# A change to a kernel

A Trainium2 kernel in raw Bass. Each change is traced through the code before it is run; then its result is given, and at the end why.

## The inputs

From the reference program:

~~~python
kernel_name = 'mk_recurrent_d2_jaxref_r8_b9d7a4'
~~~

The reference program's inputs, by name, type and shape:

~~~text
L0_attn_x: float32 [2, 1024, 256]
L0_attn_Wq: float32 [2048, 256]
L0_attn_Wk: float32 [512, 256]
L0_attn_Wv: float32 [512, 256]
L0_attn_Wo: float32 [256, 2048]
L0_ffn_gate_weight: float32 [8, 256]
L0_ffn_gate_up_weights: float32 [8, 352, 256]
L0_ffn_down_weights: float32 [8, 256, 176]
L0_ffn_shared_gate_up: float32 [704, 256]
L0_ffn_shared_down: float32 [256, 352]
L1_attn_W_in: float32 [8224, 256]
L1_attn_W_out: float32 [256, 2048]
L1_attn_gamma: float32 [2048]
L1_attn_beta: float32 [2048]
L1_attn_D: float32 [32, 64]
L1_ffn_wq_gate: int32 [704, 256]
L1_ffn_s_gate: float32 [704]
L1_ffn_wq_up: int32 [704, 256]
L1_ffn_s_up: float32 [704]
L1_ffn_wq_down: int32 [256, 704]
L1_ffn_s_down: float32 [256]
~~~

## The kernel

This version passes the check below. Parts that the changes do not touch are left out, as marked.

~~~python
from contextlib import ExitStack
import numpy as np
import concourse.bass as bass
from concourse import mybir
P = 128
F32 = mybir.dt.float32
F32R = mybir.dt.float32r
I32 = mybir.dt.int32
ALU = mybir.AluOpType
ACT = mybir.ActivationFunctionType
AX = mybir.AxisListType
B = 2
T = 1024
DM = 256
KT = DM // P
NC = T // P
HALF = 512
INNER = 2048
NT = INNER // P
KVH, REP = 4, 4
ROT = REP + 1
QKV = (REP + 2) * P
NE = 8
FE = 176
FG = 2 * FE
# ... lines 26 to 31 left out
LN_EPS = 1e-5
DEN_EPS = 1e-6
# ... lines 34 to 47 left out
class Event:
    def __init__(self, sem, credit):
        self.sem, self.credit = sem, credit
    def done(self, n):
        return n + 1 + self.credit
    def free(self, n, depth):
        return n + 1 + self.credit - depth
def build(nc, a):
    with ExitStack() as ctx:
        events = {}
        def event(name, owner, credit=16):
            e = Event(ctx.enter_context(nc.semaphore(name)), credit)
            events.setdefault(owner, []).append(e)
            return e
        def sem(name):
            return ctx.enter_context(nc.semaphore(name))
        def fixed(name, shape, dt=F32):
            return ctx.enter_context(nc.sbuf_tensor(name, shape, dt))
        x_res = fixed("x_res", [P, NC, DM])
        gate = fixed("gate", [P, NC, DM])
        xnT = [fixed(f"xnT_{s}", [P, KT, T], F32R) for s in ("hi", "lo")]
        ident4 = fixed("ident4", [P, HALF])
        causal = fixed("causal", [P, P])
        earlier = fixed("earlier", [P, NE * NE])
        w_out = fixed("w_out", [P, NT, DM])
        w_raw = fixed("w_raw", [P, KT * QKV])
        dn_raw = fixed("dn_raw", [P, 2, DT, DM])
        xn = fixed("xn", [P, 2, DM])
        router = [fixed(f"router_{s}", [P, KT, NE], F32R) for s in ("hi", "lo")]
        w_dec = [fixed(f"w_dec_{s}", [P, KT, P], F32R) for s in ("hi", "lo")]
        combine = fixed("combine", [P, 2 * G0, NC])
        combine_g = fixed("combine_g", [P, 2, 2, NC])
# ... lines 80 to 90 stand in the diff
        in_rs = fixed("in_rs", [P, 2, 1])
        gamma = fixed("gamma", [P, NT])
        beta = fixed("beta", [P, NT])
        def group():
            made = ExitStack()
            def shared(name, shape, dt=F32):
                return made.enter_context(nc.sbuf_tensor(name, shape, dt))
            return made, shared
        done, shared = group()
# ... lines 100 to 102 left out
        done, shared = group()
# ... lines 104 to 120 left out
        done, shared = group()
# ... lines 122 to 133 left out
        done, shared = group()
# ... lines 135 to 151 left out
        done, shared = group()
# ... lines 153 to 155 left out
        done, shared = group()
        yn = shared("yn", [P, 2, INNER])
        yT = shared("yT", [P, 2, NT, P])
        sg = shared("sg", [P, 2, DM])
        rin = shared("rin", [P, 2, NT])
        rin2 = shared("rin2", [P, 2, NT])
# ... lines 162 to 168 stand in the diff
        stored = sem("stored")
        phase_end = sem("phase_end")
        init_step, settled = sem("init_step"), sem("settled")
        own_dve, own_act, own_pool = sem("own_dve"), sem("own_act"), sem("own_pool")
        rin_step, rin_step2, s_prep = sem("den_step"), sem("inner_ln_step"), sem("dec_prep")
        w_split = event("w_split", "pool")
        w_hi = event("w_hi", "act")
        ln_stat, ln_var = event("ln_stat", "dve"), event("ln_var", "dve")
        ln_std, ln_rstd = event("ln_std", "act"), event("ln_rstd", "dve")
        ln_xn, ln_tr = event("ln_xn", "dve"), event("ln_tr", "pe")
        ln_hi, ln_lo = event("ln_hi", "act"), event("ln_lo", "dve")
        rt_logits, rt_dve, rt_exp = event("rt_logits", "pe"), event("rt_dve", "dve"), event("rt_exp", "act")
        gate_zero = event("gate_zero", "pool")
        f_wf = event("f_wf", "dve")
        f_gu, f_silu, f_hid = event("f_gu", "pe"), event("f_silu", "act"), event("f_hid", "dve")
        f_tr, f_hidT, f_dn, f_acc = event("f_tr", "pe"), event("f_hidT", "act"), event("f_dn", "pe"), event("f_acc", "dve")
        f_cg = event("f_cg", "dve")
        dn_made = event("dn_made", "dve")
# ... lines 187 to 190 left out
        a_sc, a_mt, a_up, a_st = event("a_sc", "pe"), event("a_mt", "dve"), event("a_up", "pe"), event("a_st", "dve")
        a_nd, a_out = event("a_nd", "pe"), event("a_out", "act")
        s_loga, s_dec = event("s_loga", "pe"), event("s_dec", "act")
        s_scan = event("s_scan", "dve")
        s_pb, s_pc, s_b, s_c = event("s_pb", "pe"), event("s_pc", "pe"), event("s_b", "act"), event("s_c", "act")
        s_cp, s_trb, s_btok = event("s_cp", "dve"), event("s_trb", "pe"), event("s_btok", "act")
# ... lines 197 to 203 stand in the diff
            for e in events[owner]:
                eng.sem_inc(e.sem, e.credit)
        def end_phase(eng, b, phase):
            eng.drain().then_inc(phase_end, 1)
            eng.wait_ge(phase_end, 4 * (b * PHASES + phase + 1))
            settle(eng)
        def settle(eng):
            eng.sem_inc(settled, 1)
        block = ctx.enter_context(nc.Block())
        @block.sync
        def _(sp):
            def weights(n, src, cols):
                sp.wait_ge(w_split.sem, w_split.done(n - 1))
                sp.dma_start(w_raw[:, 0:cols], src).then_inc(w_raw_in, 16)
            def down(slot, src):
                sp.dma_start(dn_raw[:, slot], src).then_inc(dn_in[slot], 16)
            def down_used(b, g):
                sp.wait_ge(f_dn.sem, f_dn.done((b * GRP + g) * NC + NC - 1))
            def phase_over(b, phase):
                sp.wait_ge(phase_end, 4 * (b * PHASES + phase + 1))
                settle(sp)
            sp.sem_inc(stored, 16)
# ... lines 226 to 238 stand in the diff
                    for k in range(2):
                        weights(split_ffn0(b, 2 * i + k), a["gu0"][bass.ds(2 * i + k, 1)].rearrange("g p c -> p (g c)"), KT * 2 * FG)
                        down_used(b, 2 * i + k - 2)
                        down(k, a["dn0"][bass.ds(2 * i + k, 1)].rearrange("g p (t c) -> p (g t) c", t=DT))
                weights(split_ffn0(b, G0 - 1), a["gu0"][G0 - 1], KT * 2 * FG)
                down_used(b, G0 - 3)
                down(0, a["dn0"][G0 - 1].rearrange("p (t c) -> p t c", t=DT))
                sp.dma_start(cos[:], a["cos"]).then_inc(tables_in, 16)
                sp.dma_start(sin[:], a["sin"]).then_inc(tables_in, 16)
                sp.dma_start(w_out[:], a["w_o"]).then_inc(w_out_in, 16)
                with sp.Fori(0, KVH) as i:
                    weights(split_qkv(b, i, 0), a["w_qkv"][bass.ds(i, 1)].rearrange("g p c -> p (g c)"), KT * QKV)
                for k in range(G1):
                    if k == 0:
                        weights(split_ffn1(b, 0), a["gu1"][0].bitcast(F32), KT * 2 * FG)
                        phase_over(b, 3)
                        sp.dma_start(w_out[:], a["w_out"]).then_inc(w_out_in, 16)
                        for g in range(G1):
                            sp.dma_start(s_gu[:, g, :], a["s_gu"][g:g + 1, :].broadcast_to([P, 2 * FG])).then_inc(scales_in, 16)
                        sp.dma_start(s_dn[:], a["s_dn"].broadcast_to([P, DM])).then_inc(scales_in, 16)
# ... lines 259 to 262 left out
                sp.wait_ge(s_dec.sem, s_dec.done(b))
                sp.dma_start(dec_dram, dec_t[:]).then_inc(dec_out, 16)
                sp.wait_ge(dec_out, 16 * (b + 1))
                settle(sp)
                with sp.Fori(0, HP // 2) as i:
                    for w in range(2):
                        h = 2 * i + w
                        n = b * HP + h
                        weights(split_ssm(b, h), a["w_in"][bass.ds(h, 1)].rearrange("g p c -> p (g c)"), KT * XZBC)
                        sp.wait_ge(s_out.sem, s_out.done((n - 2) * NC + NC - 1))
                        sp.dma_start(d_row[:, w, :], a["d_skip"][bass.ds(h, 1), :].broadcast_to([P, P])).then_inc(d_in[w], 16)
                        for hf in range(2):
# ... lines 275 to 283 stand in the diff
            def split_lo(n, lo, raw, hi):
# ... lines 285 to 290 stand in the diff
                split_lo(split_ffn0(b, 0), gu[0][1][:], raw, gu[0][0][:])
                end_phase(pool, b, 0)
                with pool.Fori(0, G0 // 2) as i:
# ... lines 294 to 303 left out
                def att_rotate(n, hf, r):
                    step, k = (2 * n + hf) * ROT + r, (hf * ROT + r) % 2
                    pool.wait_ge(a_mul.sem, a_mul.done(step))
                    nc.gpsimd.tensor_tensor(rb[:, k], ra[:, k], rb[:, k], ALU.add).then_inc(a_rot.sem, 1)
# ... lines 308 to 370 left out
        def _(pe):
            start(pe, "pe")
            def three_passes(out, left, right):
                steps = [(k, l, r) for k in range(KT) for l, r in SPLITS]
                for j, (k, l, r) in enumerate(steps):
                    mm = nc.tensor.matmul(out, left(l, k), right(r, k), start=(j == 0), stop=(j == len(steps) - 1))
                return mm
            def ln_transposes(n, s):
                pe.wait_ge(ln_xn.sem, ln_xn.done(n))
                pe.wait_ge(ln_lo.sem, ln_lo.free(n, 2))
                for k in range(KT):
                    mm = nc.tensor.transpose(ps[:, 6 + s, k * P:(k + 1) * P], xn[:, s, k * P:(k + 1) * P], ident4[:, 0:P])
                mm.then_inc(ln_tr.sem, 1)
            def ffn_group(b, g, slot, dn, raw_n, uses):
                def gate_up(c):
# ... lines 386 to 390 left out
                    for j in range(2):
                        mm = three_passes(ps[:, 2 * (c % 2) + j, 0:FG],
# ... lines 393 to 395 left out
                def turn(c):
                    n = (b * GRP + g) * NC + c
                    pe.wait_ge(f_hid.sem, f_hid.done(n))
                    pe.wait_ge(f_hidT.sem, f_hidT.free(n, 2))
                    for t in range(DT):
                        mm = nc.tensor.transpose(ps[:, 4 + c % 2, t * P:(t + 1) * P], hid[:, c % 2, t * P:(t + 1) * P], ident4[:, 0:P])
                    mm.then_inc(f_tr.sem, 1)
                def down(c):
                    n = (b * GRP + g) * NC + c
                    pe.wait_ge(f_hidT.sem, f_hidT.done(n))
                    pe.wait_ge(f_acc.sem, f_acc.free(n, 2))
                    for t in range(DT):
                        mm = nc.tensor.matmul(ps[:, 6 + c % 2, 0:DM], hidT[:, c % 2, t * P:(t + 1) * P], dn[:, slot, t, :],
                                              start=(t == 0), stop=(t == DT - 1))
                    mm.then_inc(f_dn.sem, 1)
                for c in range(NC + 2):
                    if c < NC:
                        gate_up(c)
                    if 1 <= c <= NC:
                        turn(c - 1)
                    if c >= 2:
# ... lines 417 to 445 stand in the diff
                                      lambda r, k: router[r][:, k, :])
                mm.then_inc(rt_logits.sem, 1)
                def loaded(slot, count):
                    return lambda: pe.wait_ge(dn_in[slot], 16 * count)
# ... lines 450 to 467 left out
                def v_turn(n, hf):
# ... lines 469 to 471 left out
                    for c in range(4):
                        mm = nc.tensor.transpose(ps[:, 7, c * P:(c + 1) * P], vT[:, c * P:(c + 1) * P], ident4[:, 0:P])
                    mm.then_inc(a_trv.sem, 1)
                def k_turn(n, hf):
# ... lines 476 to 478 left out
                    for c in range(4):
                        mm = nc.tensor.transpose(ps[:, 7, c * P:(c + 1) * P], kT[:, (4 * hf + c) * P:(4 * hf + c + 1) * P], ident4[:, 0:P])
# ... lines 481 to 506 left out
                def att_head(i, last):
                    n = b * KVH + i
                    for hf in range(2):
                        q_ahead, kv_ahead = not last or hf == 0, not last
                        nxt = (n + hf, i + hf, 1 - hf)
                        turn = (n + hf, 1 - hf)
# ... lines 513 to 547 left out
                with pe.Fori(0, KVH - 1) as i:
                    att_head(i, False)
                att_head(KVH - 1, True)
# ... lines 551 to 560 stand in the diff
                                      lambda r, k: xnT[r][:, k, hf * HALF:(hf + 1) * HALF])
                mm.then_inc(s_loga.sem, 1)
# ... lines 563 to 571 left out
                def project_b(u, w, hf):
                    pe.wait_ge(s_btok.sem, s_btok.done(u - 1))
                    three_passes(ps[:, 0, :], lambda l, k: w_in[w][l][:, k, 2 * P:3 * P],
                                 lambda r, k: xnT[r][:, k, hf * HALF:(hf + 1) * HALF]).then_inc(s_pb.sem, 1)
# ... lines 576 to 579 left out
                def b_turn(u, hf):
                    pe.wait_ge(s_b.sem, s_b.done(u))
                    for c in range(4):
                        mm = nc.tensor.transpose(ps[:, 0, c * P:(c + 1) * P], bT[:, (4 * hf + c) * P:(4 * hf + c + 1) * P], ident4[:, 0:P])
# ... lines 584 to 644 left out
                with pe.Fori(0, HP // 2 - 1) as i:
                    ssm_pairs(i, False)
                ssm_pairs(HP // 2 - 1, True)
# ... lines 648 to 664 stand in the diff
                                     ACT.Copy).then_inc(ln_hi.sem, 1)
            def ffn_group(b, g, slot, prep):
                for c in range(NC + 1):
                    if c < NC:
                        n = (b * GRP + g) * NC + c
                        act.wait_ge(f_gu.sem, f_gu.done(n))
                        act.wait_ge(f_hid.sem, f_hid.free(n, 2))
                        nc.scalar.activation(silu_g[:, c % 2], ps[:, 2 * (c % 2), 0:FG], ACT.Silu).then_inc(f_silu.sem, 1)
                    if c >= 1:
                        n = (b * GRP + g) * NC + c - 1
                        act.wait_ge(f_tr.sem, f_tr.done(n))
                        act.wait_ge(f_dn.sem, f_dn.free(n, 2))
                        nc.scalar.activation(hidT[:, (c - 1) % 2], ps[:, 4 + (c - 1) % 2, 0:DT * P], ACT.Copy).then_inc(f_hidT.sem, 1)
                    if c == 3:
                        prep()
# ... lines 680 to 716 stand in the diff
                        act.wait_ge(w_raw_in, 16 * (b * RAWS + g + 1))
                        act.wait_ge(f_gu.sem, f_gu.done((b * GRP + g - 2) * NC + NC - 1))
# ... lines 719 to 726 stand in the diff
                with act.Fori(0, G0 // 2) as i:
                    ffn_group(b, 2 * i, 0, prep0(2 * i + 1, 1))
                    ffn_group(b, 2 * i + 1, 1, prep0(2 * i + 2, 0))
                def qkv_hi(i, part):
                    if part == 0:
                        act.wait_ge(w_raw_in, 16 * (b * RAWS + G0 + i + 1))
# ... lines 733 to 741 left out
                def rope_act(n, hf, r):
                    step, k = (2 * n + hf) * ROT + r, (hf * ROT + r) % 2
# ... lines 744 to 805 left out
                v_copy(b * KVH, 1)
                with act.Fori(0, KVH - 1) as i:
# ... lines 808 to 814 stand in the diff
                act.wait_ge(own_act, b + 1)
                nc.scalar.activation(dec_t[:], dec_e[:], ACT.Exp, scale=-1.0).then_inc(s_dec.sem, 1)
# ... lines 817 to 821 left out
                def ssm_prep(h, w):
                    act.wait_ge(w_raw_in, 16 * (b * RAWS + G0 + KVH + G1 + h + 1))
# ... lines 824 to 877 left out
                btok_copy(u, 0)
                with act.Fori(0, HP // 2 - 1) as i:
# ... lines 880 to 917 stand in the diff
                        n = (b * GRP + g) * NC + c
                        if c == 0 and experts:
                            if slot is not None:
                                dve.wait_ge(f_hid.sem, f_hid.free(n, 1))
                            nc.vector.tensor_copy(combine_g[:, slot], combine[:, bass.ds(2 * g, 2), :]).then_inc(f_cg.sem, 1)
                            dve.wait_ge(f_cg.sem, f_cg.done(b * G0 + g))
                        dve.wait_ge(f_silu.sem, f_silu.done(n))
                        dve.wait_ge(f_tr.sem, f_tr.free(n, 2))
                        up = ps[:, 2 * (c % 2) + 1, :]
                        if experts:
                            for e in range(2):
                                ins = nc.vector.scalar_tensor_tensor(
                                    hid[:, c % 2, e * FE:(e + 1) * FE], up[:, e * FE:(e + 1) * FE], combine_g[:, slot, e, c:c + 1],
                                    silu_g[:, c % 2, e * FE:(e + 1) * FE], ALU.mult, ALU.mult)
                        else:
                            ins = nc.vector.tensor_tensor(hid[:, c % 2, 0:FG], up[:, 0:FG], silu_g[:, c % 2, :], ALU.mult)
                        ins.then_inc(f_hid.sem, 1)
                    if c >= 2:
                        n = (b * GRP + g) * NC + c - 2
                        dve.wait_ge(f_dn.sem, f_dn.done(n))
                        dve.wait_ge(f_acc.sem, f_acc.free(n, 8))
# ... lines 939 to 963 stand in the diff
                    ins.then_inc(rt_dve.sem, 1)
                    dve.wait_ge(rt_dve.sem, rt_dve.done(r0 + k))
                dve.wait_ge(rt_logits.sem, rt_logits.done(b))
                routed(0, nc.vector.tensor_copy(rt_l[:].rearrange("p c e -> p (c e)"), ps[:, 7, 0:NC * NE]))
                routed(1, nc.vector.tensor_reduce(rt_m[:], rt_l[:], AX.X, ALU.max))
                nc.vector.tensor_tensor(rt_l[:], rt_l[:], rt_m[:].unsqueeze(2).broadcast_to([P, NC, NE]), ALU.subtract).then_inc(rt_dve.sem, 1)
# ... lines 970 to 977 left out
                first = earlier[:].rearrange("p (e j) -> p e j", e=NE).unsqueeze(1).broadcast_to([P, NC, NE, NE])
# ... lines 979 to 1068 left out
                mask(b * KVH, 0)
                feature(b * KVH, 1, 0)
                with dve.Fori(0, KVH - 1) as i:
# ... lines 1072 to 1095 stand in the diff
                        if k == 0:
                            dve.wait_ge(scales_in, 48 * (b + 1))
                        dve.wait_ge(w_raw_in, 16 * (b * RAWS + G0 + KVH + k + 1))
                        dve.wait_ge(w_split.sem, w_split.done(split_ffn1(b, k) - 1))
                        for kk in range(KT):
                            ins = nc.vector.scalar_tensor_tensor(
                                gu_f[:, kk], w_raw[:, kk * 2 * FG:(kk + 1) * 2 * FG].bitcast(I32), ZERO_POINT,
                                s_gu[:, k], ALU.subtract, ALU.mult)
                        ins.then_inc(f_wf.sem, 1)
                        dve.wait_ge(dn_in[k], 16 * (b * (4 - k) + 4 - k))
                        nc.vector.scalar_tensor_tensor(dn_f[:, k], dn_raw[:, k].bitcast(I32), ZERO_POINT,
                                                       s_dn[:].unsqueeze(1).broadcast_to([P, DT, DM]), ALU.subtract, ALU.mult).then_inc(dn_made.sem, 1)
# ... lines 1108 to 1112 left out
                def decay_start(n, hf):
# ... lines 1114 to 1117 left out
                    for h in range(2):
                        q = slice(64 * h, 64 * h + 64)
                        ins = nc.vector.tensor_copy(dstart[q, toks].rearrange("p (c t) -> p c t", t=P)[:, :, 0],
# ... lines 1121 to 1210 left out
                decayed_scores(b * HP * NC, 0)
                with dve.Fori(0, HP // 2 - 1) as i:
# ... lines 1213 to 1241 stand in the diff
    def rows_to_k(w):
        return np.ascontiguousarray(w.T).reshape(-1, P, w.shape[0]).transpose(1, 0, 2)
# ... lines 1244 to 1274 left out
    g["ident4"] = np.tile(eye, (1, HALF // P))
# ... lines 1276 to 1293 left out
~~~

## The check

Each version is built for the chip and then run in the instruction-level simulator with its race detector on. The run must end, and the outputs must be finite and agree with the reference within bounds. A version can fail by a data race, a semaphore race, a deadlock, NaN or inf, wrong values, a read of memory that it has not written, or a refusal by the build. The simulator fills memory that was never written with NaN and refuses most reads of bytes that still belong to an earlier tile.

## Change 1, to the kernel above

~~~diff
--- before.py
+++ after.py
@@ -80,11 +80,11 @@
         den = fixed("den", [P, NC, KVH * REP])
         att_state = fixed("att_state", [P, 2, P + 1])
         ssm_state = fixed("ssm_state", [P, 2, P])
-        ln_eps = fixed("ln_eps", [P, 1])
-        ln_st = fixed("ln_st", [P, 2, 6])
-        ln_mv = fixed("ln_mv", [P, 2, 2])
-        ln_sd = fixed("ln_sd", [P, 2, 1])
-        ln_rs = fixed("ln_rs", [P, 2, 1])
+        ln_st = fixed("ln_st", [P, NC, 6])
+        ln_mv = fixed("ln_mv", [P, NC, 2])
+        ln_sd = fixed("ln_sd", [P, NC, 1])
+        ln_rs = fixed("ln_rs", [P, NC, 1])
+        eps = fixed("eps", [P, 1])
         in_st = fixed("in_st", [P, 2, 4 * 6])
         in_mv = fixed("in_mv", [P, 2, 2])
         in_sd = fixed("in_sd", [P, 2, 1])
@@ -162,7 +162,8 @@
         done.close()
         ps = ctx.enter_context(nc.psum_tensor("ps", [P, 8, 512], F32))
         dec_dram = nc.dram_tensor("dec_dram", (SH, T), F32, kind="Internal").ap()
-        consts_in, x_in, w_raw_in, tables_in = sem("consts_in"), sem("x_in"), sem("w_raw_in"), sem("tables_in")
+        consts_in, w_raw_in, tables_in = sem("consts_in"), sem("w_raw_in"), sem("tables_in")
+        x_in = [sem(f"x_in{j}") for j in range(NC // 2)]
         dn_in = [sem("dn_in0"), sem("dn_in1")]
         w_out_in, scales_in = sem("w_out_in"), sem("scales_in")
         dec_in, dec_out, d_in = [sem("dec_in0"), sem("dec_in1")], sem("dec_out"), [sem("d_in0"), sem("d_in1")]
@@ -197,7 +198,7 @@
         s_xz, s_xcopy, s_xw, s_xd = event("s_xz", "pe"), event("s_xcopy", "act"), event("s_xw", "dve"), event("s_xd", "pool")
         s_sc, s_mt, s_up, s_st = event("s_sc", "pe"), event("s_mt", "dve"), event("s_up", "pe"), event("s_st", "dve")
         s_y, s_yg, s_out = event("s_y", "pe"), event("s_yg", "dve"), event("s_out", "pool")
-        o_stat, o_std = event("o_stat", "dve"), event("o_std", "act")
+        o_var, o_std, o_rstd = event("o_var", "dve"), event("o_std", "act"), event("o_rstd", "dve")
         o_yn, o_tr, o_yT = event("o_yn", "dve"), event("o_tr", "pe"), event("o_yT", "act")
         o_mm, o_sg, o_res = event("o_mm", "pe"), event("o_sg", "dve"), event("o_res", "dve")
         def start(eng, owner):
@@ -226,13 +227,14 @@
             for dst, src in ((ident4, a["ident4"]), (causal, a["causal"]), (earlier, a["earlier"]),
                              (gamma, a["gamma"]), (beta, a["beta"])):
                 sp.dma_start(dst[:], src).then_inc(consts_in, 16)
-            sp.dma_start(x_res[:, 0, :], a["router"]).then_inc(consts_in, 16)
-            sp.dma_start(x_res[:, 1, :], a["w_dec"]).then_inc(consts_in, 16)
-            sp.wait_ge(init_step, 2)
+            sp.dma_start(gate[:, 0, :], a["router"]).then_inc(consts_in, 16)
+            sp.dma_start(gate[:, 1, :], a["w_dec"]).then_inc(consts_in, 16)
             with sp.Fori(0, B) as b:
-                sp.wait_ge(stored, 16 * (b + 1))
+                sp.wait_ge(stored, 16 * (NC // 2) * b + 16)
                 settle(sp)
-                sp.dma_start(x_res[:], a["x"][bass.ds(b, 1)].rearrange("b (c p) d -> p (b c) d", p=P)).then_inc(x_in, 16)
+                for j in range(NC // 2):
+                    sp.dma_start(x_res[:, 2 * j:2 * j + 2, :],
+                                 a["x"][bass.ds(b, 1), 2 * j * P:(2 * j + 2) * P].rearrange("b (c p) d -> p (b c) d", p=P)).then_inc(x_in[j], 16)
                 sp.wait_ge(dn_made.sem, dn_made.done(b * G1 - 1))
                 settle(sp)
                 with sp.Fori(0, G0 // 2) as i:
@@ -275,9 +277,12 @@
                             toks = slice(hf * HALF, (hf + 1) * HALF)
                             sp.wait_ge(s_scan.sem, s_scan.done(2 * n + hf - 2))
                             sp.dma_start(dec[:, :, toks], dec_dram[bass.ds(2 * h, 2), toks].partition_broadcast(P)).then_inc(dec_in[hf], 16)
-                phase_over(b, 6)
-                sp.dma_start(a["out"][bass.ds(b, 1)].rearrange("b (c p) d -> p (b c) d", p=P), x_res[:]).then_inc(stored, 16)
-            sp.wait_ge(stored, 16 * (B + 1))
+                for j in range(NC // 2):
+                    sp.wait_ge(o_res.sem, o_res.done((b * 2 + 1) * NC + 2 * j + 1))
+                    settle(sp)
+                    sp.dma_start(a["out"][bass.ds(b, 1), 2 * j * P:(2 * j + 2) * P].rearrange("b (c p) d -> p (b c) d", p=P),
+                                 x_res[:, 2 * j:2 * j + 2, :]).then_inc(stored, 16)
+            sp.wait_ge(stored, 16 * (NC // 2) * B + 16)
         @block.gpsimd
         def _(pool):
             start(pool, "pool")
@@ -285,6 +290,7 @@
                 pool.wait_ge(w_hi.sem, w_hi.done(n))
                 nc.gpsimd.tensor_tensor(lo, raw, hi, ALU.subtract).then_inc(w_split.sem, 1)
             with pool.Fori(0, B) as b:
+                pool.wait_ge(init_step, 2)
                 nc.gpsimd.memset(gate[:], 0.0)
                 nc.gpsimd.memset(hid[:, :, FG:DT * P], 0.0).then_inc(gate_zero.sem, 1)
                 raw = w_raw[:, 0:KT * 2 * FG].rearrange("p (k c) -> p k c", k=KT)
@@ -417,29 +423,42 @@
                         if c == 2:
                             uses()
                         down(c - 2)
-            def out_proj(b, layer, extra):
-                with pe.Fori(0, NC // 2) as j:
+            def out_proj(b, layer):
+                def turn(c, s):
+                    n = (b * 2 + layer) * NC + c
+                    for q in range(4):
+                        pe.wait_ge(o_yn.sem, o_yn.done(4 * n + q))
+                        pe.wait_ge(o_yT.sem, o_yT.done(4 * n + q - 4))
+                        for t in range(4):
+                            mm = nc.tensor.transpose(ps[:, q, t * P:(t + 1) * P], yn[:, s, (4 * q + t) * P:(4 * q + t + 1) * P], ident4[:, 0:P])
+                        mm.then_inc(o_tr.sem, 1)
+                def project(c, s):
+                    n = (b * 2 + layer) * NC + c
+                    pe.wait_ge(o_yT.sem, o_yT.done(4 * n + 3))
+                    pe.wait_ge(o_sg.sem, o_sg.done(n - 2))
+                    for t in range(NT):
+                        mm = nc.tensor.matmul(ps[:, 4 + s, 0:DM], yT[:, s, t, :], w_out[:, t, :], start=(t == 0), stop=(t == NT - 1))
+                    mm.then_inc(o_mm.sem, 1)
+                def step(c, s, first=False, last=False):
+                    if not last:
+                        turn(c + 1, 1 - s)
+                    project(c, s)
+                    if layer == 0 and not first:
+                        ln_transposes((b * 2 + 1) * NC + c - 1, 1 - s)
+                turn(0, 0)
+                step(0, 0, first=True)
+                step(1, 1)
+                with pe.Fori(1, NC // 2 - 1) as j:
                     for s in range(2):
-                        n = (b * 2 + layer) * NC + 2 * j + s
-                        for q in range(4):
-                            pe.wait_ge(o_yn.sem, o_yn.done(4 * n + q))
-                            pe.wait_ge(o_yT.sem, o_yT.free(4 * n + q, 4))
-                            for t in range(4):
-                                mm = nc.tensor.transpose(ps[:, q, t * P:(t + 1) * P], yn[:, s, (4 * q + t) * P:(4 * q + t + 1) * P], ident4[:, 0:P])
-                            mm.then_inc(o_tr.sem, 1)
-                    for s in range(2):
-                        n = (b * 2 + layer) * NC + 2 * j + s
-                        pe.wait_ge(o_yT.sem, o_yT.done(4 * n + 3))
-                        pe.wait_ge(o_sg.sem, o_sg.free(n, 2))
-                        for t in range(NT):
-                            mm = nc.tensor.matmul(ps[:, 4 + s, 0:DM], yT[:, s, t, :], w_out[:, t, :], start=(t == 0), stop=(t == NT - 1))
-                        mm.then_inc(o_mm.sem, 1)
-                    extra(j)
+                        step(2 * j + s, s)
+                step(NC - 2, 0)
+                step(NC - 1, 1, last=True)
+                if layer == 0:
+                    ln_transposes((b * 2 + 1) * NC + NC - 1, 1)
             pe.wait_ge(consts_in, 16 * CONSTS)
             with pe.Fori(0, B) as b:
-                with pe.Fori(0, NC // 2) as j:
-                    for s in range(2):
-                        ln_transposes(b * 2 * NC + 2 * j + s, s)
+                for c in range(NC):
+                    ln_transposes(b * 2 * NC + c, c % 2)
                 end_phase(pe, b, 0)
                 for c in range(NC):
                     mm = three_passes(ps[:, 7, c * NE:(c + 1) * NE], lambda l, k: xnT[l][:, k, c * P:(c + 1) * P],
@@ -551,10 +570,7 @@
                 end_phase(pe, b, 2)
                 pe.wait_ge(w_out_in, 16 * (2 * b + 1))
                 settle(pe)
-                def next_ln(j):
-                    for s in range(2):
-                        ln_transposes((b * 2 + 1) * NC + 2 * j + s, s)
-                out_proj(b, 0, next_ln)
+                out_proj(b, 0)
                 end_phase(pe, b, 3)
                 for hf in range(2):
                     mm = three_passes(ps[:, hf, :], lambda l, k: w_dec[l][:, k, :],
@@ -648,17 +664,16 @@
                 end_phase(pe, b, 5)
                 pe.wait_ge(w_out_in, 16 * (2 * b + 2))
                 settle(pe)
-                out_proj(b, 1, lambda j: None)
+                out_proj(b, 1)
                 end_phase(pe, b, 6)
         @block.scalar
         def _(act):
             start(act, "act")
             def split_hi(n, hi, raw):
                 nc.scalar.activation(hi, raw, ACT.Copy).then_inc(w_hi.sem, 1)
-            def ln_std_of(n, s):
+            def ln_std_of(n, slot):
                 act.wait_ge(ln_var.sem, ln_var.done(n))
-                act.wait_ge(ln_rstd.sem, ln_rstd.free(n, 2))
-                nc.scalar.activation(ln_sd[:, s, :], ln_mv[:, s, 1:2], ACT.Sqrt, bias=ln_eps[:, 0:1]).then_inc(ln_std.sem, 1)
+                nc.scalar.activation(ln_sd[:, slot, :], ln_mv[:, slot, 1:2], ACT.Sqrt, bias=eps[:, 0:1]).then_inc(ln_std.sem, 1)
             def ln_hi_of(n, c, s):
                 act.wait_ge(ln_tr.sem, ln_tr.done(n))
                 nc.scalar.activation(xnT[0][:, :, bass.ds(c * P, P)], ps[:, 6 + s, 0:DM].rearrange("p (k c) -> p k c", k=KT),
@@ -680,37 +695,58 @@
             def gate_silu(b, g):
                 act.wait_ge(f_acc.sem, f_acc.done((b * GRP + g) * NC + NC - 1))
                 nc.scalar.activation(gate[:], gate[:], ACT.Silu)
-            def out_proj(b, layer, extra):
-                with act.Fori(0, NC // 2) as j:
-                    if layer == 1:
-                        for s in range(2):
-                            n = b * NC + 2 * j + s
-                            act.wait_ge(o_stat.sem, o_stat.done(n))
-                            nc.scalar.activation(in_sd[:, s, :], in_mv[:, s, 1:2], ACT.Sqrt, bias=ln_eps[:, 0:1]).then_inc(o_std.sem, 1)
+            def out_proj(b, layer):
+                def inner_std(c, s):
+                    act.wait_ge(o_var.sem, o_var.done(b * NC + c))
+                    nc.scalar.activation(in_sd[:, s, :], in_mv[:, s, 1:2], ACT.Sqrt, bias=eps[:, 0:1]).then_inc(o_std.sem, 1)
+                def turned(c, s, between):
+                    n = (b * 2 + layer) * NC + c
+                    act.wait_ge(o_mm.sem, o_mm.done(n - 2))
+                    for q in range(4):
+                        if q == 2:
+                            between()
+                        act.wait_ge(o_tr.sem, o_tr.done(4 * n + q))
+                        if layer == 0:
+                            nc.scalar.activation(yT[:, s, 4 * q:4 * q + 4, :].rearrange("p t c -> p (t c)"), ps[:, q, :],
+                                                 ACT.Copy).then_inc(o_yT.sem, 1)
+                            continue
+                        for t in range(4):
+                            k = 4 * q + t
+                            ins = nc.scalar.activation(yT[:, s, k, :], ps[:, q, t * P:(t + 1) * P], ACT.Identity,
+                                                       bias=beta[:, k:k + 1], scale=gamma[:, k:k + 1])
+                        ins.then_inc(o_yT.sem, 1)
+                def step(c, s, first=False, roots_left=True, last=False):
+                    n1 = (b * 2 + 1) * NC + c - 1
+                    def root():
+                        if layer == 1 and roots_left:
+                            inner_std(c + 2, s)
+                        if layer == 0 and not first:
+                            ln_std_of(n1, 1 - s)
+                    if last:
+                        root()
+                    else:
+                        turned(c + 1, 1 - s, root)
+                    if layer == 0 and not first:
+                        ln_hi_of(n1, c - 1, 1 - s)
+                if layer == 1:
+                    inner_std(0, 0)
+                    turned(0, 0, lambda: inner_std(1, 1))
+                else:
+                    turned(0, 0, lambda: None)
+                step(0, 0, first=True)
+                step(1, 1)
+                with act.Fori(1, NC // 2 - 1) as j:
                     for s in range(2):
-                        n = (b * 2 + layer) * NC + 2 * j + s
-                        act.wait_ge(o_mm.sem, o_mm.free(n, 2))
-                        for q in range(4):
-                            act.wait_ge(o_tr.sem, o_tr.done(4 * n + q))
-                            if layer == 0:
-                                nc.scalar.activation(yT[:, s, 4 * q:4 * q + 4, :].rearrange("p t c -> p (t c)"), ps[:, q, :],
-                                                     ACT.Copy).then_inc(o_yT.sem, 1)
-                                continue
-                            for t in range(4):
-                                k = 4 * q + t
-                                ins = nc.scalar.activation(yT[:, s, k, :], ps[:, q, t * P:(t + 1) * P], ACT.Identity,
-                                                           bias=beta[:, k:k + 1], scale=gamma[:, k:k + 1])
-                            ins.then_inc(o_yT.sem, 1)
-                    extra(j)
+                        step(2 * j + s, s)
+                step(NC - 2, 0, roots_left=False)
+                step(NC - 1, 1, roots_left=False, last=True)
+                if layer == 0:
+                    ln_std_of((b * 2 + 1) * NC + NC - 1, 1)
+                    ln_hi_of((b * 2 + 1) * NC + NC - 1, NC - 1, 1)
             act.wait_ge(consts_in, 16 * CONSTS)
-            nc.scalar.activation(router[0][:].rearrange("p k c -> p (k c)"), x_res[:, 0, 0:KT * NE], ACT.Copy)
-            nc.scalar.activation(w_dec[0][:].rearrange("p k c -> p (k c)"), x_res[:, 1, :], ACT.Copy).then_inc(init_step, 1)
+            nc.scalar.activation(router[0][:].rearrange("p k c -> p (k c)"), gate[:, 0, 0:KT * NE], ACT.Copy)
+            nc.scalar.activation(w_dec[0][:].rearrange("p k c -> p (k c)"), gate[:, 1, :], ACT.Copy).then_inc(init_step, 1)
             with act.Fori(0, B) as b:
-                def ln_pair(j, base):
-                    for s in range(2):
-                        ln_std_of(base + 2 * j + s, s)
-                    for s in range(2):
-                        ln_hi_of(base + 2 * j + s, 2 * j + s, s)
                 raw = w_raw[:, 0:KT * 2 * FG].rearrange("p (k c) -> p k c", k=KT)
                 def prep0(g, slot):
                     def do():
@@ -719,8 +755,10 @@
                         split_hi(0, gu[slot][0][:], raw)
                     return do
                 prep0(0, 0)()
-                with act.Fori(0, NC // 2) as j:
-                    ln_pair(j, b * 2 * NC)
+                for c in range(NC):
+                    ln_std_of(b * 2 * NC + c, c)
+                for c in range(NC):
+                    ln_hi_of(b * 2 * NC + c, c, c % 2)
                 end_phase(act, b, 0)
                 act.wait_ge(rt_dve.sem, rt_dve.done(b * 9 + 2))
                 nc.scalar.activation(rt_l[:], rt_l[:], ACT.Exp).then_inc(rt_exp.sem, 1)
@@ -808,7 +846,7 @@
                     att_head(i, False)
                 att_head(KVH - 1, True)
                 end_phase(act, b, 2)
-                out_proj(b, 0, lambda j: ln_pair(j, (b * 2 + 1) * NC))
+                out_proj(b, 0)
                 end_phase(act, b, 3)
                 act.wait_ge(s_loga.sem, s_loga.done(b))
                 nc.scalar.activation(dec_e[:].rearrange("p (h c) -> p h c", h=2), ps[0:SH, 0:2, :], ACT.Exp).then_inc(own_act, 1)
@@ -880,38 +918,34 @@
                     ssm_pairs(i, False)
                 ssm_pairs(HP // 2 - 1, True)
                 end_phase(act, b, 5)
-                out_proj(b, 1, lambda j: None)
+                out_proj(b, 1)
                 end_phase(act, b, 6)
         @block.vector
         def _(dve):
             start(dve, "dve")
-            def ln_stats(n, c, s):
-                dve.wait_ge(ln_rstd.sem, ln_rstd.free(n, 2))
+            def chunk(t, c):
+                return t[:, bass.ds(c, 1), :].rearrange("p a d -> p (a d)")
+            def ln_stats(n, c, slot, before):
+                dve.wait_ge(ln_var.sem, ln_var.done(before))
                 settle(dve)
-                nc.vector.bn_stats(ln_st[:, s, :], x_res[:, bass.ds(c, 1), :].rearrange("p a d -> p (a d)")).then_inc(ln_stat.sem, 1)
+                nc.vector.bn_stats(ln_st[:, slot, :], chunk(x_res, c)).then_inc(ln_stat.sem, 1)
+            def ln_variance(n, slot, before):
                 dve.wait_ge(ln_stat.sem, ln_stat.done(n))
-                dve.wait_ge(ln_xn.sem, ln_xn.free(n, 2))
+                dve.wait_ge(ln_xn.sem, ln_xn.done(before))
                 settle(dve)
-                nc.vector.bn_aggr(ln_mv[:, s, :], ln_st[:, s, :]).then_inc(ln_var.sem, 1)
-            def ln_norm(n, c, s):
+                nc.vector.bn_aggr(ln_mv[:, slot, :], ln_st[:, slot, :]).then_inc(ln_var.sem, 1)
+            def ln_root(n, slot):
                 dve.wait_ge(ln_std.sem, ln_std.done(n))
-                nc.vector.reciprocal(ln_rs[:, s, :], ln_sd[:, s, :]).then_inc(ln_rstd.sem, 1)
+                nc.vector.reciprocal(ln_rs[:, slot, :], ln_sd[:, slot, :]).then_inc(ln_rstd.sem, 1)
+            def ln_norm(n, c, slot, s):
                 dve.wait_ge(ln_rstd.sem, ln_rstd.done(n))
-                dve.wait_ge(ln_var.sem, ln_var.done(n))
-                dve.wait_ge(ln_tr.sem, ln_tr.free(n, 2))
-                nc.vector.tensor_scalar(xn[:, s, :], x_res[:, bass.ds(c, 1), :].rearrange("p a d -> p (a d)"),
-                                        ln_mv[:, s, 0:1], ln_rs[:, s, :], ALU.subtract, ALU.mult).then_inc(ln_xn.sem, 1)
+                dve.wait_ge(ln_tr.sem, ln_tr.done(n - 2))
+                nc.vector.tensor_scalar(xn[:, s, :], chunk(x_res, c), ln_mv[:, slot, 0:1], ln_rs[:, slot, :],
+                                        ALU.subtract, ALU.mult).then_inc(ln_xn.sem, 1)
             def ln_low(n, c, s):
                 dve.wait_ge(ln_hi.sem, ln_hi.done(n))
                 nc.vector.tensor_tensor(xnT[1][:, :, bass.ds(c * P, P)], ps[:, 6 + s, 0:DM].rearrange("p (k c) -> p k c", k=KT),
                                         xnT[0][:, :, bass.ds(c * P, P)], ALU.subtract).then_inc(ln_lo.sem, 1)
-            def ln_pair(j, base):
-                for s in range(2):
-                    ln_stats(base + 2 * j + s, 2 * j + s, s)
-                for s in range(2):
-                    ln_norm(base + 2 * j + s, 2 * j + s, s)
-                for s in range(2):
-                    ln_low(base + 2 * j + s, 2 * j + s, s)
             def ffn_group(b, g, slot, experts, prep):
                 for c in range(NC + 2):
                     if c < NC:
@@ -939,25 +973,60 @@
                         nc.vector.tensor_tensor(gate[:, c - 2, :], ps[:, 6 + c % 2, 0:DM], gate[:, c - 2, :], ALU.add).then_inc(f_acc.sem, 1)
                     if c == 3:
                         prep()
-            def add_gated(n, c, s):
-                dve.wait_ge(o_mm.sem, o_mm.done(n))
-                dve.wait_ge(o_res.sem, o_res.free(n, 2))
-                nc.vector.tensor_tensor(sg[:, s], ps[:, 4 + s, 0:DM], gate[:, bass.ds(c, 1), :].rearrange("p a d -> p (a d)"), ALU.mult).then_inc(o_sg.sem, 1)
-                dve.wait_ge(o_sg.sem, o_sg.done(n))
-                xc = x_res[:, bass.ds(c, 1), :].rearrange("p a d -> p (a d)")
-                nc.vector.tensor_tensor(xc, sg[:, s], xc, ALU.add).then_inc(o_res.sem, 1)
-            nc.vector.memset(ln_eps[:], LN_EPS)
+            def out_proj(b, layer, normalise):
+                def add_gated(c, s):
+                    n = (b * 2 + layer) * NC + c
+                    dve.wait_ge(o_mm.sem, o_mm.done(n))
+                    dve.wait_ge(o_res.sem, o_res.done(n - 2))
+                    nc.vector.tensor_tensor(sg[:, s], ps[:, 4 + s, 0:DM], chunk(gate, c), ALU.mult).then_inc(o_sg.sem, 1)
+                    dve.wait_ge(o_sg.sem, o_sg.done(n))
+                    nc.vector.tensor_tensor(chunk(x_res, c), sg[:, s], chunk(x_res, c), ALU.add).then_inc(o_res.sem, 1)
+                def step(c, s, first=False, last=False):
+                    n1 = (b * 2 + 1) * NC + c
+                    if not last:
+                        normalise(c + 2, s)
+                    add_gated(c, s)
+                    if layer == 0:
+                        dve.wait_ge(o_res.sem, o_res.done(b * 2 * NC + c))
+                        ln_stats(n1, c, s, n1 - 2)
+                        ln_variance(n1, s, n1 - 2)
+                        if not first:
+                            ln_low(n1 - 1, c - 1, 1 - s)
+                        ln_root(n1, s)
+                        ln_norm(n1, c, s, s)
+                for c in range(2):
+                    normalise(c, c)
+                step(0, 0, first=True)
+                step(1, 1)
+                with dve.Fori(1, NC // 2 - 1) as j:
+                    for s in range(2):
+                        step(2 * j + s, s)
+                step(NC - 2, 0, last=True)
+                step(NC - 1, 1, last=True)
+                if layer == 0:
+                    ln_low((b * 2 + 1) * NC + NC - 1, NC - 1, 1)
+            nc.vector.memset(eps[:], LN_EPS)
             nc.vector.memset(att_state[:], 0.0)
             nc.vector.memset(ssm_state[:], 0.0)
             nc.vector.memset(combine[:, NE:2 * G0, :], 1.0)
             dve.wait_ge(init_step, 1)
-            nc.vector.tensor_tensor(router[1][:].rearrange("p k c -> p (k c)"), x_res[:, 0, 0:KT * NE], router[0][:].rearrange("p k c -> p (k c)"), ALU.subtract)
-            nc.vector.tensor_tensor(w_dec[1][:].rearrange("p k c -> p (k c)"), x_res[:, 1, :], w_dec[0][:].rearrange("p k c -> p (k c)"), ALU.subtract).then_inc(init_step, 1)
+            nc.vector.tensor_tensor(router[1][:].rearrange("p k c -> p (k c)"), gate[:, 0, 0:KT * NE], router[0][:].rearrange("p k c -> p (k c)"), ALU.subtract)
+            nc.vector.tensor_tensor(w_dec[1][:].rearrange("p k c -> p (k c)"), gate[:, 1, :], w_dec[0][:].rearrange("p k c -> p (k c)"), ALU.subtract).then_inc(init_step, 1)
             with dve.Fori(0, B) as b:
-                dve.wait_ge(x_in, 16 * (b + 1))
-                settle(dve)
-                with dve.Fori(0, NC // 2) as j:
-                    ln_pair(j, b * 2 * NC)
+                n0 = b * 2 * NC
+                for c in range(NC):
+                    if c % 2 == 0:
+                        dve.wait_ge(x_in[c // 2], 16 * (b + 1))
+                    ln_stats(n0 + c, c, c, n0 - 1)
+                    if c > 0:
+                        ln_variance(n0 + c - 1, c - 1, n0 - 1)
+                ln_variance(n0 + NC - 1, NC - 1, n0 - 1)
+                for c in range(NC):
+                    ln_root(n0 + c, c)
+                    ln_norm(n0 + c, c, c, c % 2)
+                    if c > 0:
+                        ln_low(n0 + c - 1, c - 1, 1 - c % 2)
+                ln_low(n0 + NC - 1, NC - 1, 1)
                 end_phase(dve, b, 0)
                 r0 = b * 9
                 def routed(k, ins):
@@ -1072,24 +1141,19 @@
                     att_head(i, False)
                 att_head(KVH - 1, True)
                 end_phase(dve, b, 2)
-                with dve.Fori(0, NC // 2) as j:
-                    for s in range(2):
-                        c = 2 * j + s
-                        n = b * 2 * NC + c
-                        dve.wait_ge(o_yn.sem, o_yn.free(4 * n, 8) + 3)
-                        nc.vector.tensor_scalar(rin[:, s, :], den[:, bass.ds(c, 1), :].rearrange("p a d -> p (a d)"), DEN_EPS, None, ALU.add).then_inc(rin_step, 1)
-                        dve.wait_ge(rin_step, 2 * (b * NC + c) + 1)
-                        nc.vector.reciprocal(rin2[:, s, :], rin[:, s, :]).then_inc(rin_step, 1)
-                        dve.wait_ge(rin_step, 2 * (b * NC + c) + 2)
-                        for q in range(4):
-                            dve.wait_ge(o_tr.sem, o_tr.free(4 * n + q, 8))
-                            nc.vector.tensor_tensor(yn[:, s, q * HALF:(q + 1) * HALF].rearrange("p (h e) -> p h e", e=P),
-                                                    y[:, bass.ds(c, 1), q * HALF:(q + 1) * HALF].rearrange("p a (h e) -> p (a h) e", e=P),
-                                                    rin2[:, s, 4 * q:4 * q + 4].unsqueeze(2).broadcast_to([P, 4, P]), ALU.mult).then_inc(o_yn.sem, 1)
-                    for s in range(2):
-                        add_gated(b * 2 * NC + 2 * j + s, 2 * j + s, s)
-                    dve.wait_ge(o_res.sem, o_res.done(b * 2 * NC + 2 * j + 1))
-                    ln_pair(j, (b * 2 + 1) * NC)
+                def divided(c, s):
+                    n = b * 2 * NC + c
+                    dve.wait_ge(o_yn.sem, o_yn.done(4 * n - 5))
+                    nc.vector.tensor_scalar(rin[:, s, :], chunk(den, c), DEN_EPS, None, ALU.add).then_inc(rin_step, 1)
+                    dve.wait_ge(rin_step, 2 * (b * NC + c) + 1)
+                    nc.vector.reciprocal(rin2[:, s, :], rin[:, s, :]).then_inc(rin_step, 1)
+                    dve.wait_ge(rin_step, 2 * (b * NC + c) + 2)
+                    dve.wait_ge(o_tr.sem, o_tr.done(4 * n - 5))
+                    for q in range(4):
+                        nc.vector.tensor_tensor(yn[:, s, q * HALF:(q + 1) * HALF].rearrange("p (h e) -> p h e", e=P),
+                                                chunk(y, c)[:, q * HALF:(q + 1) * HALF].rearrange("p (h e) -> p h e", e=P),
+                                                rin2[:, s, 4 * q:4 * q + 4].unsqueeze(2).broadcast_to([P, 4, P]), ALU.mult).then_inc(o_yn.sem, 1)
+                out_proj(b, 0, divided)
                 end_phase(dve, b, 3)
                 def dequant(k):
                     def do():
@@ -1213,29 +1277,25 @@
                     ssm_pairs(i, False)
                 ssm_pairs(HP // 2 - 1, True)
                 end_phase(dve, b, 5)
-                with dve.Fori(0, NC // 2) as j:
-                    for s in range(2):
-                        c = 2 * j + s
-                        n = b * NC + c
-                        n4 = 4 * ((b * 2 + 1) * NC + c)
-                        yc = y[:, bass.ds(c, 1), :].rearrange("p a d -> p (a d)")
-                        dve.wait_ge(o_yn.sem, o_yn.free(n4, 8) + 3)
-                        settle(dve)
-                        for q in range(4):
-                            ins = nc.vector.bn_stats(in_st[:, s, 6 * q:6 * q + 6], yc[:, q * HALF:(q + 1) * HALF])
-                        ins.then_inc(rin_step2, 1)
-                        dve.wait_ge(rin_step2, 2 * n + 1)
-                        settle(dve)
-                        nc.vector.bn_aggr(in_mv[:, s, :], in_st[:, s, :]).then_inc(o_stat.sem, 1)
-                        dve.wait_ge(o_std.sem, o_std.done(n))
-                        nc.vector.reciprocal(in_rs[:, s, :], in_sd[:, s, :]).then_inc(rin_step2, 1)
-                        dve.wait_ge(rin_step2, 2 * n + 2)
-                        for q in range(4):
-                            dve.wait_ge(o_tr.sem, o_tr.free(n4 + q, 8))
-                            nc.vector.tensor_scalar(yn[:, s, q * HALF:(q + 1) * HALF], yc[:, q * HALF:(q + 1) * HALF],
-                                                    in_mv[:, s, 0:1], in_rs[:, s, :], ALU.subtract, ALU.mult).then_inc(o_yn.sem, 1)
-                    for s in range(2):
-                        add_gated((b * 2 + 1) * NC + 2 * j + s, 2 * j + s, s)
+                def normalised(c, s):
+                    n = b * NC + c
+                    n4 = 4 * ((b * 2 + 1) * NC + c)
+                    dve.wait_ge(o_yn.sem, o_yn.done(n4 - 5))
+                    settle(dve)
+                    for q in range(4):
+                        ins = nc.vector.bn_stats(in_st[:, s, 6 * q:6 * q + 6], chunk(y, c)[:, q * HALF:(q + 1) * HALF])
+                    ins.then_inc(rin_step2, 1)
+                    dve.wait_ge(rin_step2, n + 1)
+                    settle(dve)
+                    nc.vector.bn_aggr(in_mv[:, s, :], in_st[:, s, :]).then_inc(o_var.sem, 1)
+                    dve.wait_ge(o_std.sem, o_std.done(n))
+                    nc.vector.reciprocal(in_rs[:, s, :], in_sd[:, s, :]).then_inc(o_rstd.sem, 1)
+                    dve.wait_ge(o_rstd.sem, o_rstd.done(n))
+                    dve.wait_ge(o_tr.sem, o_tr.done(n4 - 5))
+                    for q in range(4):
+                        nc.vector.tensor_scalar(yn[:, s, q * HALF:(q + 1) * HALF], chunk(y, c)[:, q * HALF:(q + 1) * HALF],
+                                                in_mv[:, s, 0:1], in_rs[:, s, :], ALU.subtract, ALU.mult).then_inc(o_yn.sem, 1)
+                out_proj(b, 1, normalised)
                 end_phase(dve, b, 6)
 def launch_arrays(inputs):
     f = {k: np.asarray(v) for k, v in inputs.items()}
~~~

### Trace

1. Hunks in order.
 - Tensors: `ln_st`, `ln_mv`, `ln_sd`, `ln_rs` grow from 2 to NC=8 slots; `ln_eps` becomes `eps`.
 - Semaphores: `x_in` becomes four; `o_stat` becomes `o_var` plus `o_rstd`.
 - SP: staging moves from `x_res` to `gate`; x loads and output stores go in four pairs; the phase 6 wait goes; `stored` counts 64 per batch.
 - Pool: `wait_ge(init_step, 2)` before the memset of `gate`.
 - PE: `out_proj` becomes a software pipeline over banks 0-3, 4+s, 6+s; the first LN is unrolled.
 - ACT: the same pipeline with `inner_std`, `turned`, `step`; the `ln_rstd` wait is dropped.
 - DVE: LN split into stats, variance, root, norm, low; `out_proj(b, layer, normalise)`; `divided` and `normalised`.

2. Credits. `done(n)` = n+17 and `free(n,d)` = n+17-d, so `done(n - 2)` equals `free(n,2)`. `free(4n,8)+3` = 4n+12 = `done(4n-5)`. The new `o_tr.done(4n-5)` equals the old wait for q=3, so it is stricter for q=0..2. Negative indices are met by the 16 credits.

3. Staging. Can the memset of `gate` overtake the readers? ACT copies `gate[:, 0, ...]` and `gate[:, 1, :]` and increments `init_step`; DVE waits for 1, reads both, increments to 2. Pool then writes. The Trainium skill's ScalarE and VectorE queues are strict FIFO (PSUM page), so the unincremented first instruction of each pair precedes the second. The value stays 2 in batch 1, and nothing before those increments needs Pool. Wait 1 can be met only by ACT, since DVE increments after it. `gate` has the same [P, NC, DM] shape as `x_res`, so the copies fit. Router parts reach PE through the end of phase 0.

4. x loads and stores. `stored` starts at 16; b=0 waits 16, b=1 waits 80, the end waits 144: 16+4·16·b each time, always the full total, so partial completions cannot satisfy a wait early. This is the case the DMA page warns of, and it does not arise. Each `x_in[j]` gets one DMA per batch and DVE waits 16(b+1) at even c; odd c lies in the same pair. The slice is [1,256,DM], c=2, matching `x_res[:, 2j:2j+2, :]`.

5. What did `phase_over(b, 6)` protect? Stores wait `o_res.done((2b+1)·8+2j+1)`, after both adds of the pair. At b=1 x loads wait for all stores of b=0, hence every `o_res`, `o_sg` and `o_mm`. The `w_o` load into `w_out` is thus after all projections. `cos`/`sin` may share bytes with `yn` or `yT`; their loads follow a `weights` wait on `w_split` of batch 1, and Pool must already have passed phase 0 for the later groups. `w_raw` and `dn_raw` keep their own waits. The barrier is not missed.

6. Phase 0 on DVE. b=0: for c=0..7 stats c, variance c-1; then variance 7. Nothing there needs ACT. ACT does eight `ln_std_of`, then eight `ln_hi_of`. DVE then runs root c, norm c, low c-1. At c=2 norm waits `ln_tr.done(0)`; PE has transposed 0 into bank 6. PE's transposes 2 wait `ln_lo.free(2,2)`, that is low 0, issued by DVE at c=1 after `ln_hi` 0. ACT has by then finished the roots needed by index order: root c depends only on variances. No cycle.

7. Is `ln_sd` overwritten early, now that ACT's `ln_rstd` wait is gone? `ln_var.done(n)` comes from a `bn_aggr` that first waited `ln_xn.done(before)`. In phase 0, b=1, before=15 covers every slot. In phase 3, before=n1-2 is the same slot; n1=8 has before=6, and slot 0 was last used by n=0. `ln_xn` follows `ln_rstd`, which follows the read of `ln_sd`. The same chain frees `ln_mv` and `ln_rs`; `ln_st` is freed by `ln_var.done(before)`. The dropped `ln_var` wait in `ln_norm` is recovered through ACT: `ln_var` → `ln_std` → `ln_rstd`.

8. Layer 0 pipeline, first trips.
 - DVE: divide 0, 1; step 0: divide 2, add 0, stats/variance 8, root 8, norm 8.
 - PE: turn 0, turn 1, project 0, turn 2, project 1, LN transposes 8.
 - ACT: turned 0, turned 1, turned 2 with `ln_std` 8 after q=1, then `ln_hi` 8.
 Root 8 waits `ln_std` 8; that needs `o_tr` of chunk 2 for q=0,1, which needs divide 2, already issued before add 0. `turned` 2 waits `o_mm` 0, which needs `o_yT` of chunk 0. Step 1's low 8 needs `ln_hi` 8: PE's transposes 8 need norm 8 (done) and project 1, which needs chunk 1 in `yT`. It advances.

9. Middle and last. c=4: divide 6 waits chunk 4's transposes, made in PE step 3. Root 12 waits ACT step 5's `turned(6)` q=0,1, fed by divide 6. The loop j=1,2 covers c=2..5, dividing 4..7. PE step 6 turns 7, projects 6, transposes 13; step 7 projects 7, transposes 14, then 15. ACT: step 6 root 13 and hi 13, step 7 root 14 and hi 14, tail 15. DVE steps 6, 7 need low 13, root 14, low 14, root 15: each in that order. Counts are eight everywhere, with no wait left unfed.

10. Layer 1. ACT: `inner_std` 0, turned 0 with 1, step c holds c+2, c=0..5 giving 2..7. DVE normalise 3 waits `o_std` 3, inside `turned(2)`, which needs `o_mm` 0 and two quarters of chunk 2; normalise 2 precedes. `rin_step2` now rises once per chunk, so `n + 1` matches (b=1, c=0: 9). `o_rstd` is owned by "dve", credited in `start`, indexed b·8+c. Reuse of `in_st`, `in_mv`, `in_sd`, `in_rs` follows `o_yn.done(n4-5)`, the normalisation of chunk c-2.

11. PSUM and buffers. Bank q is rewritten after `o_yT.done(4n+q-4)`; bank 4+s after `o_sg.done(n-2)`; bank 6+s after `ln_lo` of n-2, itself after ACT's read. So no two engines meet in one bank. `yT[s]` waits `o_mm.done(n-2)`; `yn[s]` waits `o_tr`; `sg[s]` waits `o_res.done(n-2)`; `xn[s]` waits `ln_tr.done(n-2)`. In layer 0 stats read `x_res` after `o_res.done(16b+c)`.

12. Names and space. Each printed `ln_eps` and `o_stat` use is replaced; `eps` is memset by DVE ahead of its first `ln_var`. Left-out lines cannot be checked for stray uses. Growth is 240 bytes per partition plus four semaphores. `chunk` yields [P, row], and later slices keep [P, 512] shapes.

13. Weighing. No fault was found. The riskiest access is ACT's write of `ln_sd` without its own wait, closed by `dve.wait_ge(ln_xn.sem, ln_xn.done(before))`. Next is the early SP run into batch 1, closed by the `stored` total. The forecast is a pass; the remaining risk lies in unseen lines and the builder.

Verdict before the run: it passes the check (chance of passing: 88 in 100).

### Result

The version passed the check.

## Why change 1 passed

A near version produced NaN or inf:

~~~text
NonfiniteError: dt.float32@ps_set:[[4096, 32], [1, 1024]]_acted has 7188 nonfinite elements, 21.93603515625%
~~~

From that version to this one (the hunks that bear on the fault; 9 others are left out):

~~~diff
--- before.py
+++ after.py
@@ -669,4 +672,7 @@
             def split_hi(n, hi, raw):
                 nc.scalar.activation(hi, raw, ACT.Copy).then_inc(w_hi.sem, 1)
+            def ln_std_of(n, slot):
+                act.wait_ge(ln_var.sem, ln_var.done(n))
+                nc.scalar.activation(ln_sd[:, slot, :], ln_mv[:, slot, 1:2], ACT.Sqrt, bias=eps[:, 0:1]).then_inc(ln_std.sem, 1)
             def ln_hi_of(n, c, s):
                 act.wait_ge(ln_tr.sem, ln_tr.done(n))
@@ -910,6 +936,6 @@
                 nc.vector.bn_aggr(ln_mv[:, slot, :], ln_st[:, slot, :]).then_inc(ln_var.sem, 1)
             def ln_root(n, slot):
-                dve.wait_ge(ln_var.sem, ln_var.done(n))
-                nc.vector.tensor_scalar(ln_rs[:, slot, :], ln_mv[:, slot, 1:2], LN_EPS, -0.5, ALU.add, ALU.mult).then_inc(ln_rstd.sem, 1)
+                dve.wait_ge(ln_std.sem, ln_std.done(n))
+                nc.vector.reciprocal(ln_rs[:, slot, :], ln_sd[:, slot, :]).then_inc(ln_rstd.sem, 1)
             def ln_norm(n, c, slot, s):
                 dve.wait_ge(ln_rstd.sem, ln_rstd.done(n))
@@ -980,4 +1006,5 @@
                 if layer == 0:
                     ln_low((b * 2 + 1) * NC + NC - 1, NC - 1, 1)
+            nc.vector.memset(eps[:], LN_EPS)
             nc.vector.memset(att_state[:], 0.0)
             nc.vector.memset(ssm_state[:], 0.0)
@@ -1265,9 +1286,9 @@
                         ins = nc.vector.bn_stats(in_st[:, s, 6 * q:6 * q + 6], chunk(y, c)[:, q * HALF:(q + 1) * HALF])
                     ins.then_inc(rin_step2, 1)
-                    dve.wait_ge(rin_step2, 2 * n + 1)
+                    dve.wait_ge(rin_step2, n + 1)
                     settle(dve)
-                    nc.vector.bn_aggr(in_mv[:, s, :], in_st[:, s, :]).then_inc(rin_step2, 1)
-                    dve.wait_ge(rin_step2, 2 * n + 2)
-                    nc.vector.tensor_scalar(in_rs[:, s, :], in_mv[:, s, 1:2], LN_EPS, -0.5, ALU.add, ALU.mult).then_inc(o_rstd.sem, 1)
+                    nc.vector.bn_aggr(in_mv[:, s, :], in_st[:, s, :]).then_inc(o_var.sem, 1)
+                    dve.wait_ge(o_std.sem, o_std.done(n))
+                    nc.vector.reciprocal(in_rs[:, s, :], in_sd[:, s, :]).then_inc(o_rstd.sem, 1)
                     dve.wait_ge(o_rstd.sem, o_rstd.done(n))
                     dve.wait_ge(o_tr.sem, o_tr.done(n4 - 5))
~~~

The easiest place to break is the arithmetic that makes the reciprocal deviation, beside the new ordering. Here ACT's `ln_std_of` computes `ACT.Sqrt` of the variance with `bias=eps[:, 0:1]`, and `ln_root` waits on `ln_std.done(n)` and runs `nc.vector.reciprocal(ln_rs[:, slot, :], ln_sd[:, slot, :])`.

The near version dropped the root. Its `ln_root` used `LN_EPS, -0.5, ALU.add, ALU.mult`, so `ln_rs` held -0.5·(variance + epsilon): wrong in sign, and rising with the variance where it should fall. The layer inputs are then unnormalised. `normalised` carried the same formula later.

The message names a view of `ps` with partition step 4096, 32 partitions and 1024 elements. The step is 8·512, the row of `ps`; 7188 of 32·1024 = 32768 is its 21.936%. With `SH` at 32, whose definition is among the left-out lines, that shape matches `ps[0:SH, 0:2, :]`, read by `ACT.Exp` into `dec_e`, the activation after the second layer norm. Likely the oversized logits overflowed the exponential.

The deciding rule comes from the code: the scale must be 1/sqrt(variance + epsilon). `ln_mv` and `ln_sd` stay safe because `ln_variance` waits `ln_xn.done(before)`, and `nc.vector.memset(eps[:], LN_EPS)` precedes every `ln_var`.

The trace in hindsight. Steps 6 to 10 decided the forecast: they ran both pipelines by number, and the recount agrees, for example `4*6-5` = 19 = `4*4+3` and root 12 fed by ACT step 5.

Step 7 closed the overwrite of `ln_sd` with the `ln_xn` chain, but looked at order alone. No step checked that Sqrt followed by reciprocal gives the right scale, which is what the near version got wrong. Change 1 keeps that arithmetic from the kernel that already passed, so the omission did not mislead the forecast.

The pass settles, for the simulator, step 12's doubt over stray uses of old names in left-out lines. Step 5's reliance on `w_raw` and `dn_raw` having their own waits rested partly on left-out lines. A chip run is not run.

To carry over. When a layer norm is split into separate variance, root and scale steps, check the value each step leaves as well as its waits: the scale must be the reciprocal square root of variance plus epsilon, so an add followed by a multiply by -0.5 cannot stand in for it.
